# Image block: attention, routed experts, a row scan, ternary feed-forward

A Trainium2 kernel in raw Bass, and a series of changes to it. Each change is traced through the code, then its result is given.

The kernel works in phases: attention and top-4 routing of 1024 tokens to 16 experts, the expert feed-forwards, a combine, a row scan and a ternary feed-forward. In `experts`, two shared units and then `n * EXPERTS` routed units take their weights through a ring of three buffers, and each operand is split into a high and a low part. ScalarE copies each routed result from `y_ps` to `y_sb`, and GpSimd stores it to `slot_y`, with `y_copied` and `y_out` guarding `y_sb`. In `scan`, 30 steps run over the 16 rows and back: TensorE multiplies row `source` into one of two pairs of PSUM banks, and VectorE adds the clamped sums to row `new` of `rows`, which is a view of `feat`. Each engine runs its own queue, and `stepped` and `scanned` order the two engines of the scan.

## The inputs

The reference program's inputs, by name, type and shape:

~~~text
x: float32 [4, 512, 16, 16]
L0_conv_w1: float32 [64, 512]
L0_conv_b1: float32 [64]
L0_conv_w2: float32 [64, 512]
L0_conv_b2: float32 [64]
L0_conv_w3: float32 [512, 512]
L0_conv_b3: float32 [512]
L0_conv_alpha: float32 [1]
L0_ffn_ln_weight: float32 [512]
L0_ffn_router_weight: float32 [512, 16]
L0_ffn_gate_up_proj: float32 [16, 512, 2048]
L0_ffn_down_proj: float32 [16, 1024, 512]
L0_ffn_shared_gate_w: float32 [512, 1024]
L0_ffn_shared_up_w: float32 [512, 1024]
L0_ffn_shared_down_w: float32 [1024, 512]
L1_conv_W: float32 [512, 512, 9, 1]
L1_conv_b: float32 [512]
L1_ffn_w1: float32 [1408, 512]
L1_ffn_w2: float32 [1408, 512]
L1_ffn_w3: float32 [512, 1408]
~~~

## The kernel

This version passes the check below. Parts that the changes do not touch are left out, as marked.

~~~python
from contextlib import ExitStack
import numpy as np
import concourse.bass as bass
from concourse import mybir
from concourse.alu_op_type import AluOpType as ALU
FP32 = mybir.dt.float32
F32R = mybir.dt.float32r
BF16 = mybir.dt.bfloat16
U32 = mybir.dt.uint32
ACT = mybir.ActivationFunctionType
AX = mybir.AxisListType
P = 128
BATCH, C, IMH, IMW = 4, 512, 16, 16
SP = IMH * IMW
TOK = BATCH * SP
NT = TOK // P
KC = C // P
D = 64
EXPERTS, TOPK = 16, 4
FF = 1024
CAP = 320
MAX_ROUNDS = -(-TOK // CAP)
ROUND_SLOTS = EXPERTS * CAP
SLOTS = (MAX_ROUNDS * EXPERTS + 2) * CAP
LN_C_EPS, LN_T_EPS, RMS_EPS = 1e-6, 1e-5, 1e-6
RSQRT_SEED = 1597463007.0
# ... lines 27 to 36 left out
def attention_and_routing(nc, io, keep):
    ctx = ExitStack()
    with ctx:
        def sb(name, shape, dt=FP32):
            return ctx.enter_context(nc.sbuf_tensor(name, shape, dt))
        def bank(name):
            return ctx.enter_context(nc.psum_tensor(name, [P, 512], FP32))
        def sem(name):
            return ctx.enter_context(nc.semaphore(name))
# ... lines 46 to 147 left out
        def _(sp):
            for n in range(BATCH):
                sp.dma_start(x_cm[:, :, n * SP:(n + 1) * SP],
                             io["x"][n].rearrange("(k p) h w -> p k (h w)", p=P)).then_inc(x_in[n], 16)
            for t in range(NT):
                sp.wait_ge(zn_ready, t + 1)
                sp.dma_start(io["tokens"][t * P:(t + 1) * P, :], zn[:, t, :]).then_inc(zn_out, 16)
            sp.wait_ge(zn_out, 16 * NT)
        @block.gpsimd
        def _(pool):
            pool.memset(ident[:, :], 0.0).then_inc(pool_step, 1)
            pool.memset(ones[:, :], 1.0).then_inc(pool_step, 1)
            pool.memset(zero_list[:, :], 0).then_inc(pool_step, 1)
            pool.wait_ge(pool_step, 3)
            pool.affine_select(out=ident[:, :], in_=ident[:, :], compare_op=ALU.not_equal, fill=1.0,
                               base=0, pattern=[[-1, P]], channel_multiplier=1).then_inc(const_ready, 1)
            pool.affine_select(out=upper[:, :], in_=ones[:, :], compare_op=ALU.is_gt, fill=0.0,
                               base=0, pattern=[[1, P]], channel_multiplier=-1).then_inc(const_ready, 1)
            pool.iota(expert_ids[:, :], pattern=[[1, EXPERTS]], base=0, channel_multiplier=0,
                      allow_small_or_imprecise_dtypes=True).then_inc(const_ready, 1)
            pool.iota(base[:, :], pattern=[[CAP, EXPERTS]], base=CAP, channel_multiplier=0,
                      allow_small_or_imprecise_dtypes=True).then_inc(const_ready, 1)
            pool.iota(token_ids[:, :], pattern=[[P, NT]], base=0, channel_multiplier=1).then_inc(const_ready, 1)
            pool.dma_start(io["slot_token"].rearrange("(p a) o -> p (a o)", p=P), zero_list[:, :]).then_inc(zeroed, 16)
            pool.wait_ge(zeroed, 16)
            pool.wait_ge(const_ready, 5)
            pool.wait_ge(slots_ready, 1)
            for t in range(NT):
                for k in range(TOPK):
                    pool.indirect_dma_start(
                        out=io["slot_token"], out_offset=bass.IndirectOffsetOnAxis(ap=slots[:, t, k:k + 1], axis=0),
                        in_=token_ids[:, t:t + 1], in_offset=None).then_inc(listed, 16)
            pool.wait_ge(listed, 16 * NT * TOPK)
# ... lines 181 to 235 left out
        def _(pe):
# ... lines 237 to 270 left out
            for s in range(NT):
# ... lines 272 to 284 left out
                nc.tensor.matmul(ps[:, 0:SP], e12[:, n % 2, 0, i * P:(i + 1) * P], e12[:, n % 2, 1, :],
                                 start=True, stop=True).then_inc(scored, 1)
                if s >= 2:
                    pe.wait_ge(x1_ready, s - 1)
                nc.tensor.matmul(pa[s % 2][:, :], ones[0:1, :], b3[:, :], start=True, stop=False)
                for k in range(KC):
                    nc.tensor.matmul(pa[s % 2][:, :], xn_cm[:, k, s * P:(s + 1) * P], w3[:, k, :],
# ... lines 292 to 306 left out
            pe.wait_ge(mask_ready, 1)
            nc.tensor.matmul(ps[:, 0:P], upper[:, :], mask[:, :, :].rearrange("p t e -> p (t e)"), start=True, stop=True)
            nc.tensor.matmul(ps[:, P:2 * P], ones[:, :], mask[:, :, :].rearrange("p t e -> p (t e)"),
                             start=True, stop=True).then_inc(counted, 1)
        @block.vector
        def _(dve):
            steps = [0]
            def link(ins):
                steps[0] += 1
                ins.then_inc(dve_step, 1)
                dve.wait_ge(dve_step, steps[0])
            V = nc.vector
# ... lines 319 to 335 left out
            for s in range(NT):
                dve.wait_ge(scored, s + 1)
                V.tensor_reduce(nmax[:, s:s + 1], ps[:, 0:SP], AX.X, ALU.max,
                                negate=True).then_inc(max_ready, 1)
                dve.wait_ge(prob_ready, s + 1)
                link(V.reciprocal(gain[:, s:s + 1], psum_row[:, s:s + 1]))
# ... lines 342 to 380 left out
            link(V.tensor_tensor(before[:, :, :], ps[:, 0:P].rearrange("p (t e) -> p t e", e=EXPERTS),
                                 run[:, 0:NT, :], ALU.add))
            link(V.tensor_tensor(slot_e[:, :, :], before[:, :, :],
                                 base[:, :].rearrange("p (o e) -> p o e", o=1).to_broadcast([P, NT, EXPERTS]), ALU.add))
            for r in range(1, MAX_ROUNDS):
                link(V.tensor_scalar(wraps[:, :, :], before[:, :, :], float(r * CAP), float(ROUND_SLOTS - CAP),
                                     ALU.is_ge, ALU.mult))
                link(V.tensor_tensor(slot_e[:, :, :], slot_e[:, :, :], wraps[:, :, :], ALU.add))
            for k in range(TOPK):
                link(V.tensor_tensor(picked[:, :, :], onehot[:, k, :, :], slot_e[:, :, :], ALU.mult))
                link(V.tensor_reduce(slot_f[:, :, k:k + 1], picked[:, :, :], AX.X, ALU.add))
            link(V.tensor_copy(slots[:, :, :], slot_f[:, :, :]))
            link(V.tensor_reduce(most[:, :], run[:, NT, :], AX.X, ALU.max))
            for r in range(1, MAX_ROUNDS):
                link(V.tensor_scalar(most2[:, r:r + 1], most[:, :], float(r * CAP), None, ALU.is_gt))
            link(V.memset(most2[:, 0:1], 1.0))
            link(V.tensor_reduce(most[:, :], most2[:, :], AX.X, ALU.add))
            V.tensor_copy(rounds[:, :], most[:, :]).then_inc(slots_ready, 1)
FH = FF // P
PIECE = 2048
PIECES = 6
RING = 3
HALF = TOK // 2
SHARED_UNITS = TOK // HALF
DOWN_K = 4
def tiles_of(n):
    return [min(P, n - j * P) for j in range(-(-n // P))]
def experts(nc, io, keep):
    ctx = ExitStack()
    with ctx:
        def sb(name, shape, dt=FP32):
            return ctx.enter_context(nc.sbuf_tensor(name, shape, dt))
        def bank(name):
            return ctx.enter_context(nc.psum_tensor(name, [P, 512], FP32))
        def sem(name):
            return ctx.enter_context(nc.semaphore(name))
        x_tm, ident, rounds = keep["x_tm"], keep["ident"], keep["rounds"]
        raw = sb("raw", [P, RING, PIECE])
        w_hi = sb("w_hi", [P, RING, PIECE], F32R)
        w_lo = sb("w_lo", [P, RING, PIECE], F32R)
        rows = sb("rows", [P, 4, C])
        slot_ids = sb("slot_ids", [P, 4], U32)
        x_hi = sb("x_hi", [P, KC, HALF], F32R)
        x_lo = sb("x_lo", [P, KC, HALF], F32R)
        gated = sb("gated", [P, 2, HALF])
        hid = sb("hid", [P, 2, HALF])
        h_hi = sb("h_hi", [P, FH, HALF], F32R)
        h_lo = sb("h_lo", [P, FH, HALF], F32R)
        y_sb = sb("y_sb", [P, 3, C])
        gate_ps = [bank("gate_ps0"), bank("gate_ps1")]
        up_ps = [bank("up_ps0"), bank("up_ps1")]
        y_ps = [bank(f"y_ps{j}") for j in range(4)]
        turn_ps = [gate_ps[0], up_ps[0], gate_ps[1], up_ps[1]]
        raw_in = [sem(f"raw_in{j}") for j in range(RING)]
        hi_ready = sem("hi_ready")
        split_ready = sem("split_ready")
        half_summed = sem("half_summed")
        shared_in = sem("shared_in")
        ids_in = sem("ids_in")
        rows_in = sem("rows_in")
        rows_turned = sem("rows_turned")
        x_hi_ready = sem("x_hi_ready")
        x_lo_ready = sem("x_lo_ready")
        gu_summed = sem("gu_summed")
        silu_ready = sem("silu_ready")
        hid_ready = sem("hid_ready")
        h_hi_ready = sem("h_hi_ready")
        h_ready = sem("h_ready")
        y_summed = sem("y_summed")
        y_copied = sem("y_copied")
        y_added = sem("y_added")
        y_out = sem("y_out")
        block = ctx.enter_context(nc.Block())
        ROUTED = tiles_of(CAP)
        SHARED = tiles_of(HALF)
        def gu_view(buf, slot):
            return buf[:, slot, :].rearrange("p (k g c) -> p k g c", k=KC, g=2)
        def down_view(buf, slot):
            return buf[:, slot, :].rearrange("p (k c) -> p k c", k=DOWN_K)
        def rounds_of(eng):
            return eng.value_load(rounds[0:1, 0:1], min_val=1, max_val=MAX_ROUNDS)
        @block.sync
        def _(sp):
            def load(U, j, sources):
                slot = j % RING
                sp.wait_ge(split_ready, U * PIECES + j + 1)
                for dst, src in sources:
                    sp.dma_start(dst, src).then_inc(raw_in[slot], 16)
            def pieces(U, gate, up, down):
                for j in range(PIECES):
                    if j < 4:
                        v = gu_view(raw, j % RING)
                        cols = slice(j * 256, (j + 1) * 256)
                        load(U, j, [(v[:, :, 0, :], gate[:, :, cols]), (v[:, :, 1, :], up[:, :, cols])])
                    else:
                        v = down_view(raw, j % RING)
                        k = (j - 4) * DOWN_K
                        load(U, j, [(v[:, 0:2, :], down[:, k:k + 2, :]), (v[:, 2:4, :], down[:, k + 2:k + 4, :])])
            for U in range(SHARED_UNITS):
                if U:
                    sp.wait_ge(rows_turned, KC * U)
                sp.dma_start(rows[:, :, :], io["tokens"][U * HALF:(U + 1) * HALF, :]
                             .rearrange("(j p) c -> p j c", p=P)).then_inc(shared_in, 16)
                pieces(U, io["sgate"].rearrange("(k p) f -> p k f", p=P), io["sup"].rearrange("(k p) f -> p k f", p=P),
                       io["sdown"].rearrange("(k p) c -> p k c", p=P))
            n = rounds_of(sp)
            with sp.Fori(0, n) as r:
                with sp.Fori(0, EXPERTS) as e:
                    gu = io["gate_up"][bass.ds(e, 1), :, :].rearrange("o (k p) f -> p (o k) f", p=P)
                    dn = io["down"][bass.ds(e, 1), :, :].rearrange("o (k p) c -> p (o k) c", p=P)
                    pieces(r * EXPERTS + e + SHARED_UNITS, gu[:, :, 0:FF], gu[:, :, FF:2 * FF], dn)
        @block.gpsimd
        def _(pool):
            def gather(u):
                pool.wait_ge(rows_turned, (u + SHARED_UNITS) * KC)
                base = (u + 1) * CAP
                ids = io["slot_token"]
                pool.dma_start(slot_ids[:, 0:2], ids[bass.ds(base, 2 * P), :]
                               .rearrange("(p j) o -> p (j o)", p=P)).then_inc(ids_in, 16)
                pool.dma_start(slot_ids[0:CAP - 2 * P, 2:3], ids[bass.ds(base + 2 * P, CAP - 2 * P), :]).then_inc(ids_in, 16)
                pool.wait_ge(ids_in, u * 32 + 32)
                pool.nop(nofuse=True)
                for j, w in enumerate(ROUTED):
                    pool.indirect_dma_start(
                        out=rows[0:w, j, :], out_offset=None, in_=io["tokens"],
                        in_offset=bass.IndirectOffsetOnAxis(ap=slot_ids[0:w, j:j + 1], axis=0)).then_inc(rows_in, 16)
            def store(v):
                pool.wait_ge(y_copied, v * len(ROUTED) + len(ROUTED))
                base = v * CAP
                pool.dma_start(io["slot_y"][bass.ds(base, 2 * P), :].rearrange("(p j) c -> p j c", p=P),
                               y_sb[:, 0:2, :]).then_inc(y_out, 16)
                pool.dma_start(io["slot_y"][bass.ds(base + 2 * P, CAP - 2 * P), :],
                               y_sb[0:CAP - 2 * P, 2, :]).then_inc(y_out, 16)
            gather(0)
            n = rounds_of(pool)
            with pool.Fori(0, n * EXPERTS) as u:
                gather(u + 1)
                store(u)
            store(n * EXPERTS)
            pool.wait_ge(y_out, n * (EXPERTS * 32) + 32)
            pool.wait_ge(rows_in, n * (EXPERTS * 48) + 48)
        @block.scalar
        def _(act):
            S = nc.scalar
            def hi(U, j):
                act.wait_ge(raw_in[j % RING], (U * (PIECES // RING) + j // RING) * 32 + 32)
                if j == 0:
                    act.wait_ge(gu_summed, U * FH)
                elif j == 1:
                    act.wait_ge(half_summed, U)
                elif j == 2:
                    act.wait_ge(y_summed, U)
                else:
                    act.wait_ge(gu_summed, U * FH + 2 * (j - 2))
                S.copy(w_hi[:, j % RING, :], raw[:, j % RING, :]).then_inc(hi_ready, 1)
            def hidden(U, m, n):
                act.wait_ge(gu_summed, U * FH + m + 1)
                S.activation(gated[:, m % 2, 0:n], gate_ps[m % 2][:, 0:n], ACT.Silu).then_inc(silu_ready, 1)
                act.wait_ge(hid_ready, U * FH + m + 1 + 2)
                S.copy(h_hi[:, m, 0:n], hid[:, m % 2, 0:n]).then_inc(h_hi_ready, 1)
            def turn(U, n):
                for k in range(KC):
                    act.wait_ge(rows_turned, U * KC + k + 1)
                    S.copy(x_hi[:, k, 0:n], turn_ps[k][:, 0:n]).then_inc(x_hi_ready, 1)
            def empty(v):
                act.wait_ge(y_summed, v + SHARED_UNITS)
                act.wait_ge(y_out, v * 32)
                for j, w in enumerate(ROUTED):
                    S.copy(y_sb[0:w, j, :], y_ps[j][0:w, :]).then_inc(y_copied, 1)
            def unit(U, n, n_next, after_two):
                hi(U, 0)
                hi(U, 1)
                after_two()
                for j in range(4):
                    hidden(U, 2 * j, n)
                    hidden(U, 2 * j + 1, n)
                    hi(U, j + 2)
                turn(U + 1, n_next)
            turn(0, HALF)
            for U in range(SHARED_UNITS):
                unit(U, HALF, HALF if U + 1 < SHARED_UNITS else CAP, lambda: None)
            act.wait_ge(y_added, SHARED_UNITS)
            n = rounds_of(act)
            with act.Fori(0, n * EXPERTS) as u:
                unit(u + SHARED_UNITS, CAP, CAP, lambda: empty(u))
            empty(n * EXPERTS)
        @block.vector
        def _(dve):
            V = nc.vector
            def lo(U, j):
                dve.wait_ge(hi_ready, U * PIECES + j + 1)
                V.tensor_tensor(w_lo[:, j % RING, :], raw[:, j % RING, :], w_hi[:, j % RING, :].bitcast(FP32),
                                ALU.subtract).then_inc(split_ready, 1)
            def hidden(U, m, n):
                dve.wait_ge(silu_ready, U * FH + m + 1)
                V.tensor_tensor(hid[:, m % 2, 0:n], gated[:, m % 2, 0:n], up_ps[m % 2][:, 0:n],
                                ALU.mult).then_inc(hid_ready, 1)
                dve.wait_ge(h_hi_ready, U * FH + m + 1)
                V.tensor_tensor(h_lo[:, m, 0:n], hid[:, m % 2, 0:n], h_hi[:, m, 0:n].bitcast(FP32),
                                ALU.subtract).then_inc(h_ready, 1)
            def turn(U, n):
                for k in range(KC):
                    dve.wait_ge(x_hi_ready, U * KC + k + 1)
                    V.tensor_tensor(x_lo[:, k, 0:n], turn_ps[k][:, 0:n], x_hi[:, k, 0:n].bitcast(FP32),
                                    ALU.subtract).then_inc(x_lo_ready, 1)
            def add_shared(U):
                dve.wait_ge(y_summed, U + 1)
                for j in range(len(SHARED)):
                    t = U * len(SHARED) + j
                    last = V.tensor_tensor(x_tm[:, t, :], x_tm[:, t, :], y_ps[j][:, :], ALU.add)
                last.then_inc(y_added, 1)
            def unit(U, n, n_next, after_two):
                lo(U, 0)
                lo(U, 1)
                after_two()
                for j in range(4):
                    hidden(U, 2 * j, n)
                    hidden(U, 2 * j + 1, n)
                    lo(U, j + 2)
                turn(U + 1, n_next)
            dve.sem_inc(split_ready, RING)
            dve.sem_inc(hid_ready, 2)
            turn(0, HALF)
            for U in range(SHARED_UNITS):
                unit(U, HALF, HALF if U + 1 < SHARED_UNITS else CAP, (lambda: None) if U == 0 else (lambda: add_shared(0)))
            add_shared(SHARED_UNITS - 1)
            n = rounds_of(dve)
            with dve.Fori(0, n * EXPERTS) as u:
                unit(u + SHARED_UNITS, CAP, CAP, lambda: None)
        @block.tensor
        def _(pe):
            T = nc.tensor
            def turn(tiles):
                for k in range(KC):
                    for j, w in enumerate(tiles):
                        mm = T.transpose(turn_ps[k][:, j * P:j * P + w], rows[0:w, j, k * P:(k + 1) * P], ident[0:w, 0:w])
                    mm.then_inc(rows_turned, 1)
            def three(out, hi_a, lo_a, hi_b, lo_b, first, last):
                T.matmul(out, hi_a, hi_b, start=first, stop=False)
                T.matmul(out, hi_a, lo_b, start=False, stop=False)
                return T.matmul(out, lo_a, hi_b, start=False, stop=last)
            def unit(U, tiles, next_tiles, next_rows, y_free):
                n = sum(tiles)
                pe.wait_ge(x_lo_ready, U * KC + KC)
                for j in range(4):
                    pe.wait_ge(split_ready, U * PIECES + j + 1 + RING)
                    hi_w, lo_w = gu_view(w_hi, j % RING), gu_view(w_lo, j % RING)
                    for i in range(2):
                        m = 2 * j + i
                        pe.wait_ge(hid_ready, U * FH + m + 1)
                        for g, ps in enumerate((gate_ps[i], up_ps[i])):
                            for k in range(KC):
                                c = slice(i * P, (i + 1) * P)
                                mm = three(ps[:, 0:n], hi_w[:, k, g, c], lo_w[:, k, g, c], x_hi[:, k, 0:n], x_lo[:, k, 0:n],
                                           k == 0, k == KC - 1)
                        mm.then_inc(gu_summed, 1)
                for d in range(2):
                    j = 4 + d
                    pe.wait_ge(split_ready, U * PIECES + j + 1 + RING)
                    if d == 0 and y_free:
                        pe.wait_ge(*y_free)
                    hi_w, lo_w = down_view(w_hi, j % RING), down_view(w_lo, j % RING)
                    for k in range(DOWN_K):
                        m = d * DOWN_K + k
                        pe.wait_ge(h_ready, U * FH + m + 1)
                        for i, w in enumerate(tiles):
                            c = slice(i * P, i * P + w)
                            mm = three(y_ps[i][0:w, :], h_hi[:, m, c], h_lo[:, m, c], hi_w[:, k, :], lo_w[:, k, :],
                                       m == 0, m == FH - 1)
                    if d == 0:
                        mm.then_inc(half_summed, 1)
                        pe.wait_ge(h_ready, U * FH + FH)
                        pe.wait_ge(next_rows[0], next_rows[1])
                        turn(next_tiles)
                    else:
                        mm.then_inc(y_summed, 1)
            pe.wait_ge(shared_in, 16)
            turn(SHARED)
            for U in range(SHARED_UNITS):
                if U + 1 < SHARED_UNITS:
                    unit(U, SHARED, SHARED, (shared_in, 16 * (U + 2)), U and (y_added, U))
                else:
                    unit(U, SHARED, ROUTED, (rows_in, 16 * len(ROUTED)), U and (y_added, U))
            pe.wait_ge(y_added, SHARED_UNITS)
            n = rounds_of(pe)
            with pe.Fori(0, n * EXPERTS) as u:
                unit(u + SHARED_UNITS, ROUTED, ROUTED, (rows_in, (u + 2) * (16 * len(ROUTED))),
                     (y_copied, (u + 1) * len(ROUTED)))
def combine(nc, io, keep):
    ctx = ExitStack()
    with ctx:
        NG = 4
        got = ctx.enter_context(nc.sbuf_tensor("got", [P, NG, C], FP32))
        got_in = [ctx.enter_context(nc.semaphore(f"got_in{j}")) for j in range(NG)]
        added = ctx.enter_context(nc.semaphore("added"))
# ... lines 676 to 678 left out
        def _(pool):
            def gather(source):
                for i in range(NT * TOPK):
                    t, k = divmod(i, TOPK)
                    if i >= NG:
                        pool.wait_ge(added, i - NG + 1)
                    pool.indirect_dma_start(
                        out=got[:, i % NG, :], out_offset=None, in_=source,
                        in_offset=bass.IndirectOffsetOnAxis(ap=slots[:, t, k:k + 1], axis=0)).then_inc(got_in[i % NG], 16)
            n = pool.value_load(keep["rounds"][0:1, 0:1], min_val=1, max_val=MAX_ROUNDS)
            with pool.If(n < 2):
                gather(io["slot_y"][0:ROUND_SLOTS + CAP, :])
            with pool.Else():
                gather(io["slot_y"])
        @block.vector
        def _(dve):
            for i in range(NT * TOPK):
                t, k = divmod(i, TOPK)
                dve.wait_ge(got_in[i % NG], 16 * (i // NG + 1))
                if k:
                    dve.wait_ge(added, i)
                nc.vector.scalar_tensor_tensor(x_tm[:, t, :], got[:, i % NG, :], aff[:, t, k:k + 1], x_tm[:, t, :],
                                               ALU.mult, ALU.add).then_inc(added, 1)
W1, W3 = 1408, 1408 // P
ROUND = 12582912.0
QEPS = 1e-5
SIDE = BATCH * IMW
def scan(nc, io, keep):
    ctx = ExitStack()
    with ctx:
        def sb(name, shape, dt=FP32):
            return ctx.enter_context(nc.sbuf_tensor(name, shape, dt))
        def bank(name):
            return ctx.enter_context(nc.psum_tensor(name, [P, 512], FP32))
        def sem(name):
            return ctx.enter_context(nc.semaphore(name))
# ... lines 715 to 735 left out
        xc_ready = sem("xc_ready")
        xc_turned = sem("xc_turned")
        feat_ready = sem("feat_ready")
        stepped = sem("stepped")
        scanned = sem("scanned")
        abs_ready = sem("abs_ready")
        abs_summed = sem("abs_summed")
        scale_ready = sem("scale_ready")
        clipped = sem("clipped")
        shifted = sem("shifted")
        ternary_ready = sem("ternary_ready")
        dve_step = sem("dve_step2")
        block = ctx.enter_context(nc.Block())
        rows = feat[:, :, :].rearrange("p k (n h w) -> p k n h w", n=BATCH, h=IMH)
        def steps(eng, one):
            with eng.Fori(0, (IMH - 2) // 2) as i:
                one(2 * i, 2 * i, 2 * i + 1, 0)
                one(2 * i + 1, 2 * i + 1, 2 * i + 2, 1)
            one(IMH - 2, IMH - 2, IMH - 1, 0)
            one(IMH - 1, IMH - 1, IMH - 2, 1)
            with eng.Fori(0, (IMH - 2) // 2) as i:
                one(2 * i + IMH, IMH - 2 - 2 * i, IMH - 3 - 2 * i, 0)
                one(2 * i + IMH + 1, IMH - 3 - 2 * i, IMH - 4 - 2 * i, 1)
        @block.sync
        def _(sp):
            sp.dma_start(conv[:, :, :], io["conv_w"].rearrange("(k p) m -> p k m", p=P)).then_inc(conv_in, 16)
            sp.dma_start(conv_b[:, :], io["conv_b"].rearrange("(a b) -> a b", a=1)).then_inc(conv_in, 16)
            for i, name in enumerate(("f1", "f2", "f3")):
                sp.dma_start(weights[:, i, :].rearrange("p (k m) -> p k m", m=io[name].shape[1]),
                             io[name].rearrange("(k p) m -> p k m", p=P)).then_inc(w_in[i], 16)
        @block.gpsimd
        def _(pool):
            pool.memset(ones_row[:, :], 1.0).then_inc(ones_ready, 1)
            pool.memset(ones_sq[:, :], 1.0).then_inc(ones_ready, 1)
            pool.wait_ge(scale_ready, 1)
            for i in range(3):
                if i >= 2:
                    pool.wait_ge(ternary_ready, i - 1)
                nc.gpsimd.tensor_scalar(scaled[:, i % 2, :], weights[:, i, :], w_scale[:, i:i + 1], 1.0,
                                        ALU.mult, ALU.min).then_inc(clipped, 1)
                pool.wait_ge(clipped, i + 1)
                nc.gpsimd.tensor_scalar(scaled[:, i % 2, :], scaled[:, i % 2, :], -1.0, ROUND,
                                        ALU.max, ALU.add).then_inc(shifted, 1)
        @block.scalar
        def _(act):
            for t in range(NT):
                act.wait_ge(xc_turned, t + 1)
                nc.scalar.copy(feat[:, :, t * P:(t + 1) * P],
                               turn_ps[t % 2][:, :].rearrange("p (k m) -> p k m", k=KC)).then_inc(feat_ready, 1)
            for i in range(3):
                act.wait_ge(w_in[i], 16)
                if i:
                    act.wait_ge(abs_ready, i)
                nc.scalar.activation(scaled[:, 0, :], weights[:, i, :], ACT.Abs,
                                     accum_out=abs_sum[:, i:i + 1]).then_inc(abs_ready, 1)
            for i in range(3):
                act.wait_ge(shifted, i + 1)
                nc.scalar.activation(ternary[:, i, :], scaled[:, i % 2, :], ACT.Copy, bias=-ROUND).then_inc(ternary_ready, 1)
        @block.tensor
        def _(pe):
            T = nc.tensor
            for t in range(NT):
                pe.wait_ge(xc_ready, t + 1)
                if t >= 2:
                    pe.wait_ge(feat_ready, t - 1)
                for k in range(KC):
                    mm = T.transpose(turn_ps[t % 2][:, k * P:(k + 1) * P], xc[:, t % 2, k * P:(k + 1) * P], ident[:, :])
                mm.then_inc(xc_turned, 1)
            pe.wait_ge(ones_ready, 2)
            pe.wait_ge(conv_in, 32)
            pe.wait_ge(feat_ready, NT)
            def one(s, source, new, parity):
                pe.wait_ge(scanned, 2 * s)
                for m in range(KC):
                    ps = step_ps[parity][m // 2]
                    T.matmul(ps[:, (m % 2) * SIDE:(m % 2 + 1) * SIDE], conv_b[:, m * P:(m + 1) * P], ones_row[:, :],
                             start=(m % 2 == 0), stop=False, skip_group_check=True)
                for k in range(KC):
                    if k % 2 == 0:
                        pe.wait_ge(scanned, 2 * s + k // 2 + 1)
                        pe.nop(nofuse=True)
                    for m in range(KC):
                        ps = step_ps[parity][m // 2]
                        mm = T.matmul(ps[:, (m % 2) * SIDE:(m % 2 + 1) * SIDE].rearrange("p (n w) -> p n w", n=BATCH),
                                      conv[:, k, m * P:(m + 1) * P], rows[:, k, :, source, :],
                                      start=False, stop=(k == KC - 1), skip_group_check=True)
                        if k == KC - 1 and m % 2:
                            mm.then_inc(stepped, 1)
            steps(pe, one)
            pe.wait_ge(abs_ready, 3)
            T.matmul(sum_ps[:, 0:3], ones_sq[:, :], abs_sum[:, :], start=True, stop=True).then_inc(abs_summed, 1)
        @block.vector
        def _(dve):
            V = nc.vector
            done = [0]
            def link(ins):
                done[0] += 1
                ins.then_inc(dve_step, 1)
                dve.wait_ge(dve_step, done[0])
            dve.sem_inc(scanned, 2)
            for t in range(NT):
                link(V.bn_stats(st[:, t, :], x_tm[:, t, :]))
                link(V.bn_aggr(mv[:, t, :], st[:, t, :]))
            rsqrt(nc, link, rstd[:, :], mv[:, :, 1], 1.0, LN_C_EPS, scratch)
            for t in range(NT):
                if t >= 2:
                    dve.wait_ge(xc_turned, t - 1)
                V.tensor_scalar(xc[:, t % 2, :], x_tm[:, t, :], mv[:, t, 0:1], rstd[:, t:t + 1],
                                ALU.subtract, ALU.mult).then_inc(xc_ready, 1)
            dve.wait_ge(feat_ready, NT)
            def one(s, source, new, parity):
                for g in range(2):
                    dve.wait_ge(stepped, 2 * s + g + 1)
                    dve.nop(nofuse=True)
                    for m in (2 * g, 2 * g + 1):
                        ps = step_ps[parity][g][:, (m % 2) * SIDE:(m % 2 + 1) * SIDE].rearrange("p (n w) -> p n w", n=BATCH)
                        ins = V.scalar_tensor_tensor(rows[:, m, :, new, :], ps, 0.0, rows[:, m, :, new, :],
                                                     ALU.max, ALU.add)
                    ins.then_inc(scanned, 1)
            steps(dve, one)
            dve.wait_ge(abs_summed, 1)
            link(V.tensor_scalar(inv_ws[:, :], sum_ps[:, 0:3], 1.0 / (C * W1), QEPS, ALU.mult, ALU.max))
            V.reciprocal(w_scale[:, :], inv_ws[:, :]).then_inc(scale_ready, 1)
def ternary_ffn(nc, io, keep):
    ctx = ExitStack()
    with ctx:
        def sb(name, shape, dt=FP32):
            return ctx.enter_context(nc.sbuf_tensor(name, shape, dt))
        def bank(name):
            return ctx.enter_context(nc.psum_tensor(name, [P, 512], FP32))
        def sem(name):
            return ctx.enter_context(nc.semaphore(name))
        x_tm, ident, feat = keep["x_tm"], keep["ident"], keep["feat"]
        ternary, inv_ws = keep["ternary"], keep["inv_ws"]
        ident_b = sb("ident_b", [P, P], BF16)
        st = sb("st3", [P, NT, 6])
        mv = sb("mv3", [P, NT, 2])
        rstd = sb("rstd3", [P, NT])
        scratch = sb("scratch3", [P, 2])
        z = sb("z3", [P, 2, C])
        zsq = sb("zsq3", [P, C])
        stat = sb("stat", [P, NT, 16])
        zr = sb("zr", [P, C])
        q = sb("q", [P, 2, C], BF16)
        q_cm = sb("q_cm", [P, 2, KC, P], BF16)
        silu = sb("silu", [P, 2, 512])
        h = sb("h", [P, 2, W1])
        hsq = sb("hsq", [P, W1])
        hr = sb("hr", [P, 2, W1])
        hq = sb("hq", [P, 2, W1], BF16)
        h_cm = sb("h_cm", [P, 2, W3, P], BF16)
        out_cm = sb("out_cm", [P, KC, TOK])
        gu_ps = [bank("g0"), bank("u0"), bank("g1"), bank("u1")]
        ht_ps = [bank("ht0"), bank("ht1")]
        x_ps = bank("x_ps")
        y_ps = bank("y3_ps")
        ident_ready = sem("ident_ready")
        stack_turned = sem("stack_turned")
        x3_ready = sem("x3_ready")
        z_ready = sem("z3_ready")
        zsq_ready = sem("zsq3_ready")
        q_ready = sem("q_ready")
        q_turned = sem("q_turned")
        q_cm_ready = sem("q_cm_ready")
        gu_summed = sem("gu3_summed")
        silu_ready = sem("silu3_ready")
        h_ready = sem("h3_ready")
        hsq_ready = sem("hsq_ready")
        hscale_ready = sem("hscale_ready")
        hr_ready = sem("hr_ready")
        hq_ready = sem("hq_ready")
        h_turned = sem("h_turned")
        h_cm_ready = sem("h_cm_ready")
        y_summed = sem("y3_summed")
        x4_ready = sem("x4_ready")
        x4_turned = sem("x4_turned")
        out_ready = sem("out_ready")
        out_sent = sem("out_sent")
        dve_step = sem("dve_step3")
        block = ctx.enter_context(nc.Block())
        PARTS = [(0, 512), (512, 512), (1024, 384)]
        w1 = ternary[:, 0, :].rearrange("p (k m) -> p k m", m=W1)
        w2 = ternary[:, 1, :].rearrange("p (k m) -> p k m", m=W1)
        w3 = ternary[:, 2, :].rearrange("p (k m) -> p k m", m=C)
        INV_Q, Q, G_SCALE, U_SCALE, HMAX, HSS, HRMS, HA, HQ, Y_SCALE, ZMAX, ZSS, ZRMS, ZA = range(14)
        def col(t, i):
            return stat[:, t, i:i + 1]
        def half(ps, n=512):
            return ps[:, :].bitcast(BF16)[:, 0:n]
        @block.sync
        def _(sp):
            for n in range(BATCH):
                sp.wait_ge(out_ready, 2 * n + 2)
                sp.dma_start(io["out"][n].rearrange("(k p) h w -> p k (h w)", p=P),
                             out_cm[:, :, n * SP:(n + 1) * SP]).then_inc(out_sent, 16)
            sp.wait_ge(out_sent, 16 * BATCH)
        @block.scalar
        def _(act):
            S = nc.scalar
            S.copy(ident_b[:, :], ident[:, :]).then_inc(ident_ready, 1)
            def square_z(t):
                act.wait_ge(z_ready, t + 1)
                if t:
                    act.wait_ge(zsq_ready, t)
                S.activation(zsq[:, :], z[:, t % 2, :], ACT.Square, accum_out=col(t, ZSS)).then_inc(zsq_ready, 1)
            def q_copy(t):
                act.wait_ge(q_turned, t + 1)
                S.copy(q_cm[:, t % 2, :, :], half(ht_ps[1]).rearrange("p (k m) -> p k m", k=KC)).then_inc(q_cm_ready, 1)
            square_z(0)
            q_copy(0)
            square_z(1)
            for t in range(NT + 2):
                if t < NT:
                    for i, (c, n) in enumerate(PARTS):
                        g = 3 * t + i
                        act.wait_ge(gu_summed, g + 1)
                        if g >= 2:
                            act.wait_ge(h_ready, g - 1)
                        S.activation(silu[:, g % 2, 0:n], gu_ps[2 * (g % 2)][:, 0:n], ACT.Silu,
                                     scale=col(t, G_SCALE)).then_inc(silu_ready, 1)
                    act.wait_ge(h_ready, 3 * t + 3)
                    if t:
                        act.wait_ge(hsq_ready, t)
                    S.activation(hsq[:, :], h[:, t % 2, :], ACT.Square, accum_out=col(t, HSS)).then_inc(hsq_ready, 1)
                if 1 <= t <= NT:
                    s = t - 1
                    act.wait_ge(h_turned, s + 1)
                    S.copy(h_cm[:, s % 2, 0:8, :], half(ht_ps[0], 1024).rearrange("p (k m) -> p k m", k=8)).then_inc(h_cm_ready, 1)
                    S.copy(h_cm[:, s % 2, 8:W3, :], half(ht_ps[1], 384).rearrange("p (k m) -> p k m", k=3)).then_inc(h_cm_ready, 1)
                if t + 2 < NT:
                    square_z(t + 2)
                if t + 1 < NT:
                    q_copy(t + 1)
                if t < NT:
                    act.wait_ge(hscale_ready, t + 1)
                    S.activation(hr[:, t % 2, :], h[:, t % 2, :], ACT.Copy, bias=ROUND, scale=col(t, HQ)).then_inc(hr_ready, 1)
                if t >= 2:
                    s = t - 2
                    act.wait_ge(x4_turned, s + 1)
                    S.copy(out_cm[:, :, s * P:(s + 1) * P], x_ps[:, :].rearrange("p (k m) -> p k m", k=KC)).then_inc(out_ready, 1)
        @block.tensor
        def _(pe):
            T = nc.tensor
# ... lines 979 to 987 left out
            def turn_q(t):
                pe.wait_ge(q_ready, t + 1)
                if t >= 2:
                    pe.wait_ge(h_cm_ready, 2 * (t - 1))
                for k in range(KC):
                    mm = T.transpose(half(ht_ps[1])[:, k * P:(k + 1) * P], q[:, t % 2, k * P:(k + 1) * P], ident_b[:, :])
                mm.then_inc(q_turned, 1)
# ... lines 995 to 1044 left out
        def _(dve):
            V = nc.vector
            done = [0]
            def link(ins):
                done[0] += 1
                ins.then_inc(dve_step, 1)
                dve.wait_ge(dve_step, done[0])
            def quant_scale(t, rms, top, a, to, inv):
                link(V.tensor_scalar(col(t, a), col(t, top), col(t, rms), QEPS, ALU.mult, ALU.max))
                link(V.tensor_scalar(col(t, inv), col(t, a), 1.0 / 127.0, None, ALU.mult))
                link(V.reciprocal(col(t, to), col(t, a)))
                return V.tensor_scalar(col(t, to), col(t, to), col(t, rms), 127.0, ALU.mult, ALU.mult)
            def norm(t):
# ... lines 1058 to 1065 left out
                dve.wait_ge(z_ready, t + 1)
                link(V.tensor_reduce(col(t, ZMAX), z[:, t % 2, :], AX.X, ALU.max, apply_absolute_value=True))
            def quant(t):
                dve.wait_ge(zsq_ready, t + 1)
# ... lines 1070 to 1078 left out
            for t in range(NT + 1):
                if t < NT:
# ... lines 1081 to 1087 left out
                    dve.wait_ge(h_ready, 3 * t + 3)
                    link(V.tensor_reduce(col(t, HMAX), h[:, t % 2, :], AX.X, ALU.max, apply_absolute_value=True))
                    dve.wait_ge(hsq_ready, t + 1)
                    rsqrt(nc, link, col(t, HRMS), col(t, HSS), 1.0 / W1, RMS_EPS, scratch)
# ... lines 1092 to 1103 left out
def program(nc, io):
    with ExitStack() as ctx:
        def sb(name, shape, dt=FP32):
            return ctx.enter_context(nc.sbuf_tensor(name, shape, dt))
# ... lines 1108 to 1122 left out
def kernel(**inputs):
# ... lines 1124 to 1138 left out
    io = {k: nc.dram_tensor(f"in_{k}", v.shape, FP32, kind="ExternalInput").ap() for k, v in host.items()}
    io["tokens"] = nc.dram_tensor("tokens", (TOK, C), FP32, kind="Internal").ap()
    io["slot_token"] = nc.dram_tensor("slot_token", (SLOTS, 1), U32, kind="Internal").ap()
    io["slot_y"] = nc.dram_tensor("slot_y", (SLOTS, C), FP32, kind="Internal").ap()
    io["out"] = nc.dram_tensor("out", a["x"].shape, FP32, kind="ExternalOutput").ap()
# ... lines 1144 to 1147 left out
~~~

## The check

Each version is built for the chip and then run in the instruction-level simulator with its race detector on. The run must end, and the outputs must be finite and agree with the reference within bounds. A version can fail by a data race (a PSUM bank conflict among them), a semaphore race, a deadlock, NaN or inf, wrong values, a read of memory that it has not written, or a refusal by the build. The simulator fills memory that was never written with NaN and refuses most reads of bytes that still belong to an earlier tile.

## Change 1, to the kernel above

~~~diff
--- before.py
+++ after.py
@@ -450,6 +450,7 @@
         y_copied = sem("y_copied")
         y_added = sem("y_added")
         y_out = sem("y_out")
+        y_free = sem("y_free")
         block = ctx.enter_context(nc.Block())
         ROUTED = tiles_of(CAP)
         SHARED = tiles_of(HALF)
@@ -511,6 +512,9 @@
                                y_sb[:, 0:2, :]).then_inc(y_out, 16)
                 pool.dma_start(io["slot_y"][bass.ds(base + 2 * P, CAP - 2 * P), :],
                                y_sb[0:CAP - 2 * P, 2, :]).then_inc(y_out, 16)
+                pool.wait_ge(y_out, v * 32 + 32)
+                pool.sem_inc(y_free, 1)
+            pool.sem_inc(y_free, 1)
             gather(0)
             n = rounds_of(pool)
             with pool.Fori(0, n * EXPERTS) as u:
@@ -805,15 +809,13 @@
             pe.wait_ge(conv_in, 32)
             pe.wait_ge(feat_ready, NT)
             def one(s, source, new, parity):
-                pe.wait_ge(scanned, 2 * s)
+                pe.wait_ge(scanned, 2 * s + 1)
                 for m in range(KC):
                     ps = step_ps[parity][m // 2]
                     T.matmul(ps[:, (m % 2) * SIDE:(m % 2 + 1) * SIDE], conv_b[:, m * P:(m + 1) * P], ones_row[:, :],
                              start=(m % 2 == 0), stop=False, skip_group_check=True)
                 for k in range(KC):
-                    if k % 2 == 0:
-                        pe.wait_ge(scanned, 2 * s + k // 2 + 1)
-                        pe.nop(nofuse=True)
+                    pe.wait_ge(scanned, 2 * s + k // 2 + 1)
                     for m in range(KC):
                         ps = step_ps[parity][m // 2]
                         mm = T.matmul(ps[:, (m % 2) * SIDE:(m % 2 + 1) * SIDE].rearrange("p (n w) -> p n w", n=BATCH),
@@ -846,7 +848,6 @@
             def one(s, source, new, parity):
                 for g in range(2):
                     dve.wait_ge(stepped, 2 * s + g + 1)
-                    dve.nop(nofuse=True)
                     for m in (2 * g, 2 * g + 1):
                         ps = step_ps[parity][g][:, (m % 2) * SIDE:(m % 2 + 1) * SIDE].rearrange("p (n w) -> p n w", n=BATCH)
                         ins = V.scalar_tensor_tensor(rows[:, m, :, new, :], ps, 0.0, rows[:, m, :, new, :],
~~~

The change adds a semaphore `y_free`, raised once up front and after each `store` waits on `y_out`, raises the bias matmuls' `scanned` threshold in `scan`, makes the other wait per `k`, and drops two nops. Two things are to be checked: whether accesses to `rows` and `step_ps` stay ordered without the nops, and whether the wait inside `store` can always be met.

In step s, VectorE's group g updates blocks 2g and 2g + 1 of row `new`, and its second instruction raises `scanned`. After `dve.sem_inc(scanned, 2)` that brings the count to 2s + g + 3. The banks of step s were last read in step s − 2, which ends at 2s, so `2 * s + 1` covers them and also group 0 of step s − 1. The waits per `k` ask for 2s + 1, 2s + 1, 2s + 2 and 2s + 2, the counts of the groups that wrote those blocks. At s = 0 the largest is 2, which the seed meets. VectorE's waits on `stepped` are untouched: group g of step s waits for the k = 3, m = 2g + 1 matmul of that step, which is the last into its bank and stands behind every earlier read of row `new` on TensorE's queue.

By the Trainium skill's PSUM page a nop is a sequencer instruction; here it carries no semaphore, so the `wait_ge` lines hold the order alone.

When `pool.wait_ge(y_out, v * 32 + 32)` runs, v + 1 stores of 32 counts each have been issued, so the transfers under way supply the whole count. Nothing waits on the new `y_free`; TensorE's `y_free` is a parameter of `unit`.

Verdict: it passes the check.

Result: the version passed the check.

## Change 2, on top of change 1

~~~diff
--- before.py
+++ after.py
@@ -521,7 +521,6 @@
                 gather(u + 1)
                 store(u)
             store(n * EXPERTS)
-            pool.wait_ge(y_out, n * (EXPERTS * 32) + 32)
             pool.wait_ge(rows_in, n * (EXPERTS * 48) + 48)
         @block.scalar
         def _(act):
@@ -815,7 +814,9 @@
                     T.matmul(ps[:, (m % 2) * SIDE:(m % 2 + 1) * SIDE], conv_b[:, m * P:(m + 1) * P], ones_row[:, :],
                              start=(m % 2 == 0), stop=False, skip_group_check=True)
                 for k in range(KC):
-                    pe.wait_ge(scanned, 2 * s + k // 2 + 1)
+                    if k % 2 == 0:
+                        pe.wait_ge(scanned, 2 * s + k // 2 + 2)
+                        pe.nop(nofuse=True)
                     for m in range(KC):
                         ps = step_ps[parity][m // 2]
                         mm = T.matmul(ps[:, (m % 2) * SIDE:(m % 2 + 1) * SIDE].rearrange("p (n w) -> p n w", n=BATCH),
@@ -834,7 +835,7 @@
                 done[0] += 1
                 ins.then_inc(dve_step, 1)
                 dve.wait_ge(dve_step, done[0])
-            dve.sem_inc(scanned, 2)
+            dve.sem_inc(scanned, 3)
             for t in range(NT):
                 link(V.bn_stats(st[:, t, :], x_tm[:, t, :]))
                 link(V.bn_aggr(mv[:, t, :], st[:, t, :]))
@@ -848,6 +849,7 @@
             def one(s, source, new, parity):
                 for g in range(2):
                     dve.wait_ge(stepped, 2 * s + g + 1)
+                    dve.nop(nofuse=True)
                     for m in (2 * g, 2 * g + 1):
                         ps = step_ps[parity][g][:, (m % 2) * SIDE:(m % 2 + 1) * SIDE].rearrange("p (n w) -> p n w", n=BATCH)
                         ins = V.scalar_tensor_tensor(rows[:, m, :, new, :], ps, 0.0, rows[:, m, :, new, :],
~~~

The change removes the closing `y_out` wait in `experts`, seeds `scanned` with 3, raises the threshold for the matmuls over `rows` by one, makes that wait once per two `k`, and restores both nops. Two things are to be checked: whether the last stores into `slot_y` land before `combine` gathers, and whether both `scanned` thresholds in `one` match the new seed.

`store(v)` issues two DMAs of 16 counts and then runs `pool.wait_ge(y_out, v * 32 + 32)`. The calls run from v = 0 to v = `n * EXPERTS`, so the last one waits for `n * EXPERTS * 32 + 32`, the same count as the removed line. Exactly that many counts have been issued by then. The Trainium skill's DMA page says that the full 16 of a DMA means all its data landed. GpSimd therefore leaves `experts` with `slot_y` complete, and the same engine issues the gathers of `combine` afterwards.

With `dve.sem_inc(scanned, 3)`, group g of step s brings `scanned` to 2s + g + 4. The bias wait, `2 * s + 1`, equals the end of step s − 2, the last reader of those banks. `2 * s + k // 2 + 2` is 2s + 2 at k = 0 and 2s + 3 at k = 2, the ends of groups 0 and 1 of step s − 1. Blocks 1 and 3 follow the waits taken for blocks 0 and 2. At s = 0 the thresholds are 1, 2 and 3, and the seed of 3 meets all of them.

Verdict: it passes the check.

Result: the version passed the check.

## Change 3, on top of change 2

~~~diff
--- before.py
+++ after.py
@@ -547,7 +547,7 @@
                     S.copy(x_hi[:, k, 0:n], turn_ps[k][:, 0:n]).then_inc(x_hi_ready, 1)
             def empty(v):
                 act.wait_ge(y_summed, v + SHARED_UNITS)
-                act.wait_ge(y_out, v * 32)
+                act.wait_ge(y_free, v + 1)
                 for j, w in enumerate(ROUTED):
                     S.copy(y_sb[0:w, j, :], y_ps[j][0:w, :]).then_inc(y_copied, 1)
             def unit(U, n, n_next, after_two):
~~~

The change makes ScalarE's `empty` wait for `y_free` to reach `v + 1` instead of waiting for `y_out` to reach `v * 32`. Two things are to be checked: whether that count of `y_free` implies that the earlier stores have finished reading `y_sb`, and whether `empty` and `store`, each waiting on the other through `y_free` and `y_copied`, can always proceed.

`y_free` is raised once before `gather(0)` and once at the end of each `store(v)`, behind `pool.wait_ge(y_out, v * 32 + 32)`. GpSimd issues no later store before that wait passes, so the 32v + 32 counts are all the counts of stores 0 to v. A `y_free` of v + 1 is the first increment plus v finished stores, so stores 0 to v − 1 have read `y_sb`. No other instruction reads it, and the copies of `empty(v)` may overwrite it.

`empty(0)` needs `y_free` at 1, which the first increment gives. `empty(v)` brings `y_copied` to 3v + 3, which `store(v)` waits for; `store(v)` ends with `y_free` at v + 2, which `empty(v + 1)` waits for. Ahead of `store(u)` GpSimd runs `gather(u + 1)`, whose `rows_turned` count of 4(u + 3) is completed in TensorE's unit u + 1. That unit needs `rows_in` only through `gather(u)` and `y_copied` of at most 3u, from `empty(u - 1)`. `empty(u)` also waits for `y_summed` from that same unit. Among these waits, `store(u)` and `empty(u)` thus lead back to `gather(u)`, `empty(u - 1)` and `store(u - 1)`, so no circle closes.

Verdict: it passes the check.

Result: the version passed the check.

## Change 4, on top of change 2

~~~diff
--- before.py
+++ after.py
@@ -547,7 +547,7 @@
                     S.copy(x_hi[:, k, 0:n], turn_ps[k][:, 0:n]).then_inc(x_hi_ready, 1)
             def empty(v):
                 act.wait_ge(y_summed, v + SHARED_UNITS)
-                act.wait_ge(y_out, v * 32)
+                act.wait_ge(y_free, v + 1)
                 for j, w in enumerate(ROUTED):
                     S.copy(y_sb[0:w, j, :], y_ps[j][0:w, :]).then_inc(y_copied, 1)
             def unit(U, n, n_next, after_two):
@@ -815,7 +815,7 @@
                              start=(m % 2 == 0), stop=False, skip_group_check=True)
                 for k in range(KC):
                     if k % 2 == 0:
-                        pe.wait_ge(scanned, 2 * s + k // 2 + 2)
+                        pe.wait_ge(scanned, 2 * s + k // 2 + 1)
                         pe.nop(nofuse=True)
                     for m in range(KC):
                         ps = step_ps[parity][m // 2]
~~~

The change makes `empty` wait on `y_free` instead of `y_out`, and lowers by one the `scanned` threshold before TensorE's matmuls over `rows`. Two things are to be checked: whether `y_free` at `v + 1` implies that earlier stores have finished reading `y_sb`, and whether the `scanned` threshold implies that VectorE has written the `rows` blocks those matmuls read.

`store(v)` raises `y_free` only after `y_out` has reached 32v + 32, the full count of stores 0 to v, and one increment stands before `gather(0)`. At v + 1, stores 0 to v − 1 have therefore finished reading `y_sb`, and the first place holds.

In the version it starts from, VectorE seeds `scanned` with 3, so group g of step s ends at 2s + g + 4. Blocks 0 and 1 read in step s are written by group 0 of step s − 1, whose end is 2s + 2. The new threshold at k = 0 is 2s + 1, which only shows that step s − 2 is over. The wait at k = 2 lags in the same way, but stands later in the step.

In step 1 the bias wait and the k = 0 wait both ask for 3, which the seed alone supplies. TensorE then reads `rows[:, 0, :, 1, :]` for m = 0 to 3, ending in `step_ps[1][1]`. VectorE's step 0 writes that block from `step_ps[0][0]`, ordered only behind the k = 3, m = 1 matmul of step 0 through `stepped`. Read and write of `feat` are unordered.

Verdict: it fails with a data race.

Result: the version failed with a data race.

~~~text
RaceCondition: Single-core race (core 0)
WRITE(feat) without proper synchronization with prior op READ(feat) which is PE instruction #5338, but this WRITE is only synchronized with PE instructions through #5328.
Prior Instruction I-4053 :  PE Matmult out=[dt.float32@step_ps11_set+64:[[512, 128], [1, 64]]] in=[dt.float32@feat_set:R[PE_tmp_4048][[4096, 128], [256, 4], [1, 16]], dt.float32@conv_set+384:[[2048, 128], [1, 128]]] start_tensor_calc=False stop_tensor_calc=False tile_size=(128, 128) tile_position=(0, 0) 
[cut]
~~~

## Change 5, to the kernel above

~~~diff
--- before.py
+++ after.py
@@ -832,7 +832,7 @@
                 done[0] += 1
                 ins.then_inc(dve_step, 1)
                 dve.wait_ge(dve_step, done[0])
-            dve.sem_inc(scanned, 2)
+            dve.sem_inc(scanned, 3)
             for t in range(NT):
                 link(V.bn_stats(st[:, t, :], x_tm[:, t, :]))
                 link(V.bn_aggr(mv[:, t, :], st[:, t, :]))
~~~

The change raises VectorE's initial increment of `scanned` in `scan` from 2 to 3 and leaves TensorE's thresholds on that semaphore as they are. Two things are to be checked: whether the bias matmuls write `step_ps[parity]` only after VectorE has finished reading those banks, and whether the matmuls over `rows` start only after VectorE has written the blocks they read.

With `dve.sem_inc(scanned, 3)`, VectorE's group g of step s ends with `scanned` at 2s + g + 4. The bias wait is `2 * s`, and step s − 2, the last reader of these banks, ends at 2s + 1. The wait at k = 2 of step s − 1 also asks for 2s, so group 1 of step s − 2 may still be reading `step_ps[parity][1]`. This fault first arises at s = 2, where the banks of parity 0 are used again.

The matmuls over `rows` go wrong one step sooner. Blocks 0 and 1 for step s are finished at 2s + 2, but the k = 0 wait asks for 2s + 1. In step 1 the bias wait asks for 2 and the k = 0 wait for 3, and the seed meets both.

TensorE thus reads `rows[:, 0, :, 1, :]` for m = 0 to 3 without waiting for step 0. VectorE writes that block from `step_ps[0][0]` after `stepped` reaches 1, raised by the k = 3, m = 1 matmul of step 0. Nothing orders this write of `feat` against the k = 0 matmuls of step 1.

Verdict: it fails with a data race.

Result: the version failed with a data race.

~~~text
RaceCondition: Single-core race (core 0)
WRITE(feat) without proper synchronization with prior op READ(feat) which is PE instruction #5338, but this WRITE is only synchronized with PE instructions through #5328.
Prior Instruction I-4045 :  PE Matmult out=[dt.float32@step_ps11_set+64:[[512, 128], [1, 64]]] in=[dt.float32@feat_set:R[PE_tmp_4040][[4096, 128], [256, 4], [1, 16]], dt.float32@conv_set+384:[[2048, 128], [1, 128]]] start_tensor_calc=False stop_tensor_calc=False tile_size=(128, 128) tile_position=(0, 0) 
[cut]
~~~
